# A change to a kernel

A Trainium2 kernel in raw Bass. Each change is traced through the code before it is run; then its result is given, and at the end why.

## The inputs

From the reference program:

~~~python
kernel_name = 'mk_sandwich_d2_jaxref_r8_1e5724'
~~~

The reference program's inputs, by name, type and shape:

~~~text
L0_attn_x: float32 [4, 1024, 256]
L0_attn_W: float32 [256, 768]
L0_attn_b: float32 [768]
L0_ffn_gate_W_packed: int32 [2048, 128]
L0_ffn_gate_scales: float32 [2048, 8]
L0_ffn_up_W_packed: int32 [2048, 128]
L0_ffn_up_scales: float32 [2048, 8]
L0_ffn_down_W_packed: int32 [256, 1024]
L0_ffn_down_scales: float32 [256, 64]
L1_attn_Wq: float32 [256, 256]
L1_attn_Wk: float32 [256, 256]
L1_attn_Wv: float32 [256, 256]
L1_attn_Wu: float32 [256, 256]
L1_attn_Wo: float32 [256, 256]
L1_ffn_gate_w: float32 [8, 256]
L1_ffn_gate_b: float32 [8]
L1_ffn_bias: float32 [8]
L1_ffn_w1: float32 [8, 176, 256]
L1_ffn_b1: float32 [8, 176]
L1_ffn_w2: float32 [8, 256, 176]
L1_ffn_b2: float32 [8, 256]
~~~

## The kernel

This version passes the check below. Parts that the changes do not touch are left out, as marked.

~~~python
from contextlib import ExitStack
import concourse.bass as bass
from concourse import mybir
ALU = mybir.AluOpType
ACT = mybir.ActivationFunctionType
AX_X = mybir.AxisListType.X
F32 = mybir.dt.float32
F32R = mybir.dt.float32r
I32 = mybir.dt.int32
U32 = mybir.dt.uint32
FP8 = mybir.dt.float8e4
P = 128
D = 256
KC = D // P
B = 4
TOK = 4 * 1024
NT = TOK // P
GT = 4
GW = GT * P
NG = NT // GT
ST = NT // B
MLP = 2048
FC = MLP // P
E, EH = 8, 176
MH = E * EH
MC = MH // P
HD = 16
NH = D // HD
EPS = 1e-5
CREDIT = 1
NEWTON = 3
E_BASE = 2.718281828459045
FP8_UNIT = 64.0
FRONT0 = {"A": 0, "B": NG, "C": 2 * NG, "D": 3 * NG}
UPDATE0 = {"B": 0, "C": 2 * NG, "D": 3 * NG}
G0, U0, G1, U1, O0, O1, T0, T1 = range(8)
DQ = FC
LEAD = {"B": 5, "D": 9}
def in_attention_update(g):
    return 0 if isinstance(g, int) and g == 0 else g * 2 - 1
# ... lines 41 to 44 left out
def build_program(nc, x_in, wqkv, bqkv, packed, scales, wl1, wo, w1, b1, w2, b2, gate_w, gate_b, gate_bias,
                  ident_in, mask_in, sel_in, out):
    with ExitStack() as ctx:
        def place(name, shape, dt, at):
            at = (at + 31) // 32 * 32
            size = 4
            for n in shape[1:]:
                size *= n
            assert at + size <= nc.sbuf_usable_end, (name, at + size)
            return nc.alloc_sbuf_tensor_at(name, shape, dt, offset=at), at + size
        top = nc.sbuf_base
        x, top = place("x", [P, NT, D], F32, top)
        xn, top = place("xn", [P, GT, D], F32, top)
        xh0, top = place("xh0", [P, KC, GW], F32R, top)
        xh1, top = place("xh1", [P, KC, GW], F32R, top)
        xl0, top = place("xl0", [P, KC, GW], F32R, top)
        xl1, top = place("xl1", [P, KC, GW], F32R, top)
        xh, xl = (xh0, xh1), (xl0, xl1)
        ident, top = place("ident", [P, P], F32, top)
        fstats, top = place("fstats", [P, GT, 6], F32, top)
        fmv, top = place("fmv", [P, GT, 2], F32, top)
        fvar, top = place("fvar", [P, GT], F32, top)
        frstd, top = place("frstd", [P, GT], F32, top)
        ustats, top = place("ustats", [P, GT, 6], F32, top)
        umv, top = place("umv", [P, GT, 2], F32, top)
        uvar, top = place("uvar", [P, GT], F32, top)
        urstd, top = place("urstd", [P, GT], F32, top)
        unm, top = place("unm", [P, GT], F32, top)
        neghalf, top = place("neghalf", [P, 64], F32, top)
        colsum, top = place("colsum", [P, NG, 6], F32, top)
        coltot, top = place("coltot", [P, B, 6], F32, top)
        colrn, top = place("colrn", [P, B, 4], F32, top)
        colkv, top = place("colkv", [P, B, 2], F32, top)
        colc, top = place("colc", [P, NG, 2], F32, top)
        bq, top = place("bq", [P, 6], F32, top)
        b1s, region_q = place("b1s", [P, MC], F32, top)
        qT, region_w = place("qT", [P, KC, TOK], F32, region_q)
        wch, at = place("wch", [P, KC, 4 * D], F32R, region_q)
        wcl, at = place("wcl", [P, KC, 4 * D], F32R, at)
        woh, at = place("woh", [P, KC, D], F32R, at)
        wol, at = place("wol", [P, KC, D], F32R, at)
        wcraw, at = place("wcraw", [P, KC, 5 * D], F32, region_w - KC * 5 * D * 4)
        assert at <= region_w
        sel, at = place("sel", [2 * E, MH], F32, region_q)
        selr, at = place("selr", [2 * E, MH], F32R, at)
        assert at <= region_q + 2 * KC * 4 * D * 4
        gw, at = place("gw", [P, KC, E], F32, region_w - KC * 5 * D * 4)
        gwh, at = place("gwh", [P, KC, E], F32R, at)
        gwl, at = place("gwl", [P, KC, E], F32R, at)
        gb, at = place("gb", [P, 2, E], F32, at)
        gbs, at = place("gbs", [P, E], F32, at)
        b2s, at = place("b2s", [2 * E, D], F32, at)
        b2h, at = place("b2h", [2 * E, D], F32R, at)
        b2l, at = place("b2l", [2 * E, D], F32R, at)
        score, at = place("score", [P, GT, E], F32, at)
        best, at = place("best", [P, GT, 8], F32, at)
        besti, at = place("besti", [P, GT, 8], U32, at)
        bestf, at = place("bestf", [P, GT, 8], F32, at)
        iota, at = place("iota", [P, E], F32, at)
        gap, at = place("gap", [P, GT], F32, at)
        ebase, at = place("ebase", [P, GT], F32, at)
        second, at = place("second", [P, GT], F32, at)
        denom, at = place("denom", [P, GT], F32, at)
        gate1, at = place("gate1", [P, GT], F32, at)
        gate2, at = place("gate2", [P, GT], F32, at)
        pick1, at = place("pick1", [P, GT, E], F32, at)
        pick2, at = place("pick2", [P, GT, E], F32, at)
        comb, at = place("comb", [P, GT, 2 * E], F32R, at)
        combT0, at = place("combT0", [2 * E, GW], F32R, at)
        combT1, at = place("combT1", [2 * E, GW], F32R, at)
        combT = (combT0, combT1)
        assert at <= region_w
        wah, at = place("wah", [P, KC, 3 * D], F32R, region_w)
        wal, region_f = place("wal", [P, KC, 3 * D], F32R, at)
        hid0, at = place("hid0", [P, GW], F32, region_w)
        hid1, at = place("hid1", [P, GW], F32, at)
        hh0, at = place("hh0", [P, GW], F32R, at)
        hh1, at = place("hh1", [P, GW], F32R, at)
        hl0, at = place("hl0", [P, GW], F32R, at)
        hl1, at = place("hl1", [P, GW], F32R, at)
        assert at <= region_f
        hid, hh, hl = (hid0, hid1), (hh0, hh1), (hl0, hl1)
        wfh, at = place("wfh", [P, DQ, 3, 2, P], F32R, region_f)
        wfl, region_s = place("wfl", [P, DQ, 3, 2, P], F32R, at)
        waraw, _ = place("waraw", [P, KC, 3 * D], F32, region_s - KC * 3 * D * 4)
        qh, at = place("qh", [P, KC, ST * P], F32R, region_f)
        ql, at = place("ql", [P, KC, ST * P], F32R, at)
        kvh0, at = place("kvh0", [P, 2 * D], F32R, at)
        kvh1, at = place("kvh1", [P, 2 * D], F32R, at)
        kvl0, at = place("kvl0", [P, 2 * D], F32R, at)
        kvl1, at = place("kvl1", [P, 2 * D], F32R, at)
        kvh, kvl = (kvh0, kvh1), (kvl0, kvl1)
        us, at = place("us", [P, NT, D], F32, at)
        obuf, at = place("obuf", [P, ST, D], F32, at)
        sq, at = place("sq", [P, GT, D], F32, at)
        oh, at = place("oh", [P, KC, GW], F32R, at)
        ol, at = place("ol", [P, KC, GW], F32R, at)
        state, at = place("state", [P, KC, P], F32, at)
        stateh, at = place("stateh", [P, KC, P], F32R, at)
        statel, at = place("statel", [P, KC, P], F32R, at)
        mask, at = place("mask", [P, P], F32, at)
        hsum, at = place("hsum", [P, ST * NH], F32, at)
        hrstd, at = place("hrstd", [P, ST * NH], F32, at)
        hwork, at = place("hwork", [P, ST * NH], F32, at)
        w1raw_at = region_s - KC * MH * 4
        assert at <= w1raw_at
        w1raw, _ = place("w1raw", [P, KC, MH], F32, w1raw_at)
        w2raw, _ = place("w2raw", [P, MC, D], F32, region_w)
        w1h, at = place("w1h", [P, KC, MH], F32R, region_f)
        w1l, at = place("w1l", [P, KC, MH], F32R, at)
        w2h, at = place("w2h", [P, MC, D], F32R, at)
        w2l, at = place("w2l", [P, MC, D], F32R, at)
        assert at <= w1raw_at
        pk, at = place("pk", [P, 3, P], I32, region_s)
        sc, at = place("sc", [P, 3, P], F32, at)
        code, at = place("code", [P, 3, P], I32, at)
        field, at = place("field", [P, 3, P], I32, at)
        ksb, at = place("ksb", [P, GW], F32, at)
        weight, at = place("weight", [P, 3, 2, P], F32, at)
        rT, at = place("rT", [P, KC, GW], F32, region_s)
        ry, at = place("ry", [P, GT, D], F32, at)
        ps = ctx.enter_context(nc.psum_tensor("ps", [P, 8, GW], F32))
        def token_major(bank):
            return ps[:, bank:bank + 2, :].rearrange("p b (t c) -> p (b t) c", t=2)
        tok_banks = token_major(T0)
        names = ("w1_hi w1_lo w2_hi w2_lo sel_hi rt_hi rt_lo sel_raw u_neg "
                 "waited consts x_even x_odd wa_raw pk_in sc_in wc_raw wd_raw out_stored "
                 "half_ready wa_hi wa_lo "
                 "f_stats f_mv f_var f_rstd f_xn f_turned f_hi f_lo "
                 "u_turned u_stats u_mv u_var u_rstd u_nm u_normed u_added u_scaled "
                 "proj k_copied k_done v_done q_done "
                 "dq_f dq_code dq_scale dq_w dq_hi dq_lo "
                 "col_tot col_rn col_c0 col_c "
                 "pre_ready up_ready act_done hid_ready hid_hi hid_lo down_done "
                 "acc_copied "
# ... lines 180 to 183 left out
                 ).split()
        S = {n: ctx.enter_context(nc.semaphore(n)) for n in names}
        x_loaded = (S["x_even"], S["x_odd"])
        block = ctx.enter_context(nc.Block())
        def apart(eng):
            eng.sem_inc(S["waited"], 1)
        def sequences(eng, first, last, body):
            with eng.Fori(first, last + 1) as b:
                body(b)
# ... lines 193 to 209 left out
            body(B - 1, last_b=True)
        @block.sync
        def _(sp):
            sp.dma_start(ident[:], ident_in).then_inc(S["consts"], 16)
            sp.dma_start(bq[:], bqkv).then_inc(S["consts"], 16)
            sp.dma_start(b1s[:], b1).then_inc(S["consts"], 16)
            sp.dma_start(x[:, 0:GT, :], x_in[0:GT].rearrange("t p c -> p t c")).then_inc(S["x_even"], 16)
            sp.dma_start(waraw[:], wqkv).then_inc(S["wa_raw"], 16)
            sp.dma_start(x[:, GT:2 * GT, :], x_in[GT:2 * GT].rearrange("t p c -> p t c")).then_inc(S["x_odd"], 16)
            def phase_a(b, last_b=False):
                for half in range(2):
                    g = b * 2 + half
                    if not last_b:
                        sp.wait_ge(x_loaded[half], b * 16 + 16)
                        sp.dma_start(x[:, bass.ds(g * GT + 2 * GT, GT), :],
                                     x_in[bass.ds(g * GT + 2 * GT, GT)].rearrange("t p c -> p t c")) \
                            .then_inc(x_loaded[half], 16)
                    for s in range(2):
                        step = g * 2 + s
                        sp.wait_ge(S["dq_code"], CREDIT + step)
                        sp.dma_start(pk[:], packed[bass.ds(step, 1)].rearrange("o p (m c) -> (o p) m c", m=3)) \
                            .then_inc(S["pk_in"], 16)
                        sp.wait_ge(S["dq_w"], CREDIT + step)
                        rows = scales[bass.ds(step * 8, 8)].unsqueeze(1).to_broadcast([8, 16, 3 * P])
                        sp.dma_start(sc[:].rearrange("p m c -> p (m c)"), rows).then_inc(S["sc_in"], 16)
            sequences(sp, 0, B - 2, phase_a)
            phase_a(B - 1, last_b=True)
            sp.wait_ge(S["u_scaled"], NG)
# ... lines 238 to 260 left out
        def _(pe):
            def product(dst, terms, start=True, stop=True, group_check=True):
                n = len(terms)
                for k, (ah, al, bh, bl) in enumerate(terms):
                    pe.matmul(dst, ah, bl, start=start and k == 0, stop=False, skip_group_check=not group_check)
                    pe.matmul(dst, ah, bh, start=False, stop=False, skip_group_check=not group_check)
                    last = pe.matmul(dst, al, bh, start=False, stop=stop and k == n - 1,
                                     skip_group_check=not group_check)
                return last
            def front(F, updates):
                if not (isinstance(updates, int) and updates == 0):
                    pe.wait_ge(S["u_normed"], updates)
                if not (isinstance(F, int) and F == 0):
                    pe.wait_ge(S["f_lo"], F * 2)
                pe.wait_ge(S["f_xn"], F + 1)
                for k in range(KC):
                    for t in range(GT):
                        last = pe.transpose(ps[:, T0 + k, t * P:(t + 1) * P], xn[:, t, k * P:(k + 1) * P], ident[:])
                last.then_inc(S["f_turned"], 1)
            def update_turn(updates, fronts):
                if not (isinstance(updates, int) and updates == 0):
                    pe.wait_ge(S["u_normed"], updates)
                pe.wait_ge(S["f_lo"], fronts * 2)
                for t in range(GT):
                    for k in range(KC):
                        last = pe.transpose(tok_banks[:, t, k * P:(k + 1) * P], rT[:, k, t * P:(t + 1) * P], ident[:])
                last.then_inc(S["u_turned"], 1)
            def front_ready(F):
                pe.wait_ge(S["f_hi"], F * 2 + 2)
                pe.wait_ge(S["f_lo"], F * 2 + 2)
            pe.wait_ge(S["consts"], 48)
            front(0, 0)
            pe.wait_ge(S["wa_hi"], 1)
            pe.wait_ge(S["wa_lo"], 1)
            def phase_a(b, last_b=False):
                for half in range(2):
# ... lines 297 to 300 left out
                    for n, (m, bank, reader) in enumerate(order):
# ... lines 302 to 307 left out
                        cols = slice(m * P, (m + 1) * P)
                        product(ps[:, bank, :], [(wah[:, k, cols], wal[:, k, cols], xh[half][:, k, :], xl[half][:, k, :])
                                                 for k in range(KC)]).then_inc(S["proj"], 1)
                        if n == 3 and not (last_b and half == 1):
                            front(g + 1, 0)
            sequences(pe, 0, B - 2, phase_a)
            phase_a(B - 1, last_b=True)
# ... lines 315 to 349 left out
                    last = product(ps[:, O0 + m, :], [(wfh[:, step, 2, c % 2, :], wfl[:, step, 2, c % 2, :],
                                                       hh[slot][:], hl[slot][:])], start=c == 0, stop=c == FC - 1)
                return last
            def attention_turn(g):
                pe.wait_ge(S["u_scaled"], g + 1)
                update_turn(in_attention_update(g), g + FRONT0["B"])
            def mlp_slot(g, half, c, left, prev):
                if c == 1 and prev is not None:
                    result_turn("B", prev)
                if c == 5 and left > 0:
                    attention_turn(g + 1)
                if c == 10:
                    front(g + (FRONT0["B"] + 1), g * 2 + 2 if left > 0 else 2 * NG - 1)
            attention_turn(0)
            front(FRONT0["B"], 1)
            front_ready(FRONT0["B"])
            pe.wait_ge(S["dq_hi"], DQ)
            pe.wait_ge(S["dq_lo"], CREDIT + DQ)
            run_groups(pe, LEAD["B"], FC, *hidden_layer("B", FC, mlp_pre, mlp_down, mlp_slot))
# ... lines 369 to 529 left out
            run_groups(pe, LEAD["D"], MC, *hidden_layer("D", MC, expert_pre, expert_down, expert_slot))
            result_turn("D", NG - 1, True)
        @block.scalar
        def _(act):
            def front(F, half):
                act.wait_ge(S["f_turned"], F + 1)
                for k in range(KC):
                    act.activation(xh[half][:, k, :], ps[:, T0 + k, :], ACT.Copy).then_inc(S["f_hi"], 1)
            def update(n, bank=T0):
                act.wait_ge(S["u_rstd"], n + 1)
                act.wait_ge(S["u_nm"], n + 1)
                act.wait_ge(S["u_added"], n)
                for t in range(GT):
                    last = act.activation(ry[:, t, :], token_major(bank)[:, t, :], ACT.Identity,
                                          bias=unm[:, t:t + 1], scale=urstd[:, t:t + 1])
                last.then_inc(S["u_normed"], 1)
            act.sem_inc(S["k_done"], CREDIT)
# ... lines 547 to 552 left out
            def phase_a(b, last_b=False):
                for half in range(2):
# ... lines 555 to 569 left out
                            dequant_hi(0)
                    if not (last_b and half == 1):
                        front(g + 1, 1 - half)
                    for m in range(KC):
                        act.wait_ge(S["proj"], g * 6 + (5 + m))
                        act.activation(qT[:, m, bass.ds(g * GW, GW)], ps[:, 4 + m, :], ACT.Identity,
                                       bias=bq[:, m:m + 1])
# ... lines 577 to 580 left out
            sequences(act, 0, B - 2, phase_a)
            phase_a(B - 1, last_b=True)
            def copy_acc(g, phase, n):
                act.wait_ge(S["down_done"], g * FC + FC if phase == "B" else g * MC + (NG * FC + MC))
                act.wait_ge(S["u_turned"], n)
                for m in range(KC):
                    act.activation(rT[:, m, :], ps[:, O0 + m, :], ACT.Copy).then_inc(S["acc_copied"], 1)
            def hidden_layer(phase, chunks, func, bias, slot_work):
                n0 = 0 if phase == "B" else NG * FC
                def chunk(g, half, c, left):
                    n = g * chunks + (c + n0)
                    par = (half * chunks + c) % 2
                    act.wait_ge(S["pre_ready"], n + 1)
                    act.activation(hid[par][:], ps[:, par * 2, :], func, bias=bias(c)).then_inc(S["act_done"], 1)
                    act.wait_ge(S["hid_ready"], n + 1)
                    if not (isinstance(n, int) and n < 2):
                        act.wait_ge(S["down_done"], n - 1)
                    act.activation(hh[par][:], hid[par][:], ACT.Copy).then_inc(S["hid_hi"], 1)
                return (lambda: None), chunk, slot_work
            def mlp_slot(g, half, c, left, prev):
                if c == 0 and prev is not None:
                    copy_acc(prev, "B", prev * 2 + 2)
                if c == 4 and prev is not None:
                    update(prev * 2 + 2)
                if c == 8 and left > 0:
                    update(in_attention_update(g + 1))
                if c == 12:
                    front(g + (FRONT0["B"] + 1), 1 - half)
                if c == 14 and left == 0:
                    act.wait_ge(S["wc_raw"], 32)
                    act.activation(wch[:], wcraw[:, :, 0:4 * D], ACT.Copy).then_inc(S["wc_hi"], 1)
                    act.activation(woh[:], wcraw[:, :, 4 * D:5 * D], ACT.Copy).then_inc(S["wc_hi"], 1)
            update(0)
            front(FRONT0["B"], 0)
            act.preload_act_table(ACT.Gelu_apprx_tanh)
            run_groups(act, LEAD["B"], FC, *hidden_layer("B", FC, ACT.Gelu_apprx_tanh, lambda c: 0.0, mlp_slot))
            copy_acc(NG - 1, "B", 2 * NG - 1)
            act.preload_act_table(ACT.Silu)
            def kv_u(g, t):
# ... lines 620 to 703 left out
            act.wait_ge(S["sel_raw"], 16)
            act.activation(selr[:], sel[:], ACT.Copy).then_inc(S["sel_hi"], 1)
            update(NG - 1 + UPDATE0["C"])
            run_groups(act, LEAD["D"], MC, *hidden_layer("D", MC, ACT.Silu, lambda c: b1s[:, c:c + 1], expert_slot))
            copy_acc(NG - 1, "D", NG - 1 + UPDATE0["D"])
            update(NG - 1 + UPDATE0["D"])
        @block.vector
        def _(dve):
            dve.memset(neghalf[:], -0.5).then_inc(S["half_ready"], 1)
            dve.sem_inc(S["dq_code"], CREDIT)
            dve.sem_inc(S["v_done"], CREDIT)
            dve.sem_inc(S["o_lo"], CREDIT)
            def front_stats(F, g, updates):
                dve.wait_ge(S["u_added"], updates)
                apart(dve)
                for t in range(GT):
                    last = dve.bn_stats(fstats[:, t, :], x[:, bass.ds(g * GT + t, 1), :].rearrange("p o c -> p (o c)"))
                last.then_inc(S["f_stats"], 1)
                dve.wait_ge(S["f_stats"], F + 1)
                apart(dve)
                for t in range(GT):
                    last = dve.bn_aggr(fmv[:, t, :], fstats[:, t, :])
                last.then_inc(S["f_mv"], 1)
            def front_norm(F, g):
                dve.wait_ge(S["f_rstd"], F + 1)
                dve.wait_ge(S["f_turned"], F)
                for t in range(GT):
                    last = dve.tensor_scalar(xn[:, t, :], x[:, bass.ds(g * GT + t, 1), :].rearrange("p o c -> p (o c)"),
                                             fmv[:, t, 0:1], frstd[:, t:t + 1], ALU.subtract, ALU.mult)
                last.then_inc(S["f_xn"], 1)
            def front_lo(F, half):
                for k in range(KC):
                    dve.wait_ge(S["f_hi"], F * 2 + (k + 1))
                    dve.tensor_tensor(xl[half][:, k, :], ps[:, T0 + k, :], xh[half][:, k, :].bitcast(F32),
                                      ALU.subtract).then_inc(S["f_lo"], 1)
            def update_stats(n, bank=T0):
                dve.wait_ge(S["u_turned"], n + 1)
                apart(dve)
                for t in range(GT):
                    last = dve.bn_stats(ustats[:, t, :], token_major(bank)[:, t, :])
                last.then_inc(S["u_stats"], 1)
                dve.wait_ge(S["u_stats"], n + 1)
                if not (isinstance(n, int) and n == 0):
                    dve.wait_ge(S["u_nm"], n)
                apart(dve)
                for t in range(GT):
                    last = dve.bn_aggr(umv[:, t, :], ustats[:, t, :])
                last.then_inc(S["u_mv"], 1)
            dve.wait_ge(S["x_even"], 16)
            front_stats(0, 0, 0)
            front_norm(0, 0)
            dve.wait_ge(S["wa_hi"], 1)
# ... lines 756 to 758 left out
            def phase_a(b, last_b=False):
                for half in range(2):
                    g = b * 2 + half
                    def codes(s):
                        step = g * 2 + s
                        f0 = step * 6
                        dve.wait_ge(S["sc_in"], step * 16 + 16)
                        dve.tensor_scalar(sc[:], sc[:], FP8_UNIT, None, ALU.mult).then_inc(S["dq_scale"], 1)
                        dve.wait_ge(S["pk_in"], step * 16 + 16)
                        dve.wait_ge(S["dq_w"], CREDIT + step)
                        dve.tensor_scalar(code[:], pk[:], 0x07, 2, ALU.bitwise_and, ALU.logical_shift_left) \
                            .then_inc(S["dq_f"], 1)
                        for n, (bitmask, shift) in enumerate(((0x08, 4), (0x70, 6), (0x80, 8))):
                            dve.wait_ge(S["dq_f"], f0 + (2 * n + 1))
                            dve.tensor_scalar(field[:], pk[:], bitmask, shift, ALU.bitwise_and,
                                              ALU.logical_shift_left).then_inc(S["dq_f"], 1)
                            dve.wait_ge(S["dq_f"], f0 + (2 * n + 2))
                            dve.tensor_tensor(code[:], code[:], field[:], ALU.bitwise_or) \
                                .then_inc(S["dq_f" if n < 2 else "dq_code"], 1)
                    front_next = not (last_b and half == 1)
                    if front_next:
                        gn = g + 1
# ... lines 781 to 794 left out
                    v_sum(1)
                    if front_next:
                        front_lo(gn, 1 - half)
                    codes(1)
            sequences(dve, 0, B - 2, phase_a)
            phase_a(B - 1, last_b=True)
            dve.wait_ge(S["k_done"], CREDIT + 2 * NG)
            dve.wait_ge(S["q_done"], CREDIT + 2 * NG)
            dve.wait_ge(S["v_done"], CREDIT + 2 * NG)
            sums = colsum[:].rearrange("p (b h) s -> p b h s", h=2)
            dve.tensor_tensor(coltot[:], sums[:, :, 0, :], sums[:, :, 1, :], ALU.add).then_inc(S["col_tot"], 1)
            dve.wait_ge(S["col_tot"], 1)
            dve.wait_ge(S["col_rn"], 1)
            dve.tensor_tensor(colkv[:], coltot[:, :, 4:6], colrn[:, :, 0:2], ALU.mult).then_inc(S["col_c0"], 1)
            dve.wait_ge(S["col_c0"], 1)
            factor = colc[:].rearrange("p (b h) c -> p b h c", h=2)
            for half in range(2):
                dve.tensor_tensor(factor[:, :, half, :], colkv[:], colrn[:, :, 2:4], ALU.mult).then_inc(S["col_c"], 1)
            dve.wait_ge(S["col_c"], 2)
            def scale(g, n):
                dve.wait_ge(S["u_turned"], n)
                for m in range(KC):
                    last = dve.tensor_scalar(rT[:, m, :], qT[:, m, bass.ds(g * GW, GW)],
                                             colc[:, bass.ds(g, 1), m], None, ALU.mult)
                last.then_inc(S["u_scaled"], 1)
            def hidden_layer(phase, chunks, slot_work):
                n0 = 0 if phase == "B" else NG * FC
                def chunk(g, half, c, left):
                    n = g * chunks + (c + n0)
                    par = (half * chunks + c) % 2
                    dve.wait_ge(S["act_done"], n + 1)
                    dve.wait_ge(S["up_ready"], n + 1)
                    dve.tensor_tensor(hid[par][:], hid[par][:], ps[:, par * 2 + 1, :], ALU.mult) \
                        .then_inc(S["hid_ready"], 1)
                    dve.wait_ge(S["hid_hi"], n + 1)
                    dve.tensor_tensor(hl[par][:], hid[par][:], hh[par][:].bitcast(F32), ALU.subtract) \
                        .then_inc(S["hid_lo"], 1)
                return (lambda: None), chunk, slot_work
            def mlp_slot(g, half, c, left, prev):
                if c == 3 and prev is not None:
                    update_stats(prev * 2 + 2)
                if left > 0:
                    n = g * 2 + 1
# ... lines 838 to 857 left out
                        .then_inc(S["wc_lo"], 1)
                    dve.tensor_tensor(wol[:], wcraw[:, :, 4 * D:5 * D], woh[:].bitcast(F32), ALU.subtract) \
                        .then_inc(S["wc_lo"], 1)
            scale(0, 0)
            update_stats(0)
            front_stats(FRONT0["B"], 0, 1)
            front_norm(FRONT0["B"], 0)
            front_lo(FRONT0["B"], 0)
# ... lines 866 to 919 left out
            def step(g, half, seq=None, h=None):
                first = isinstance(g, int) and g == 0
                F = g + (FRONT0["C"] + 1)
# ... lines 923 to 961 left out
            RC = 9
# ... lines 963 to 1048 left out
        def _(pool):
# ... lines 1050 to 1052 left out
            def front(F):
                pool.wait_ge(S["f_mv"], F + 1)
                pool.wait_ge(S["f_xn"], F)
                apart(pool)
                pool.tensor_scalar(fvar[:], fmv[:, :, 1], EPS, None, ALU.add).then_inc(S["f_var"], 1)
                pool.wait_ge(S["f_var"], F + 1)
                pool.tensor_tensor(frstd[:], fvar[:], neghalf[:, 0:GT], ALU.pow).then_inc(S["f_rstd"], 1)
            def update(n, g):
                pool.wait_ge(S["u_mv"], n + 1)
                apart(pool)
                pool.tensor_scalar(uvar[:], umv[:, :, 1], EPS, None, ALU.add).then_inc(S["u_var"], 1)
                pool.tensor_scalar(unm[:], umv[:, :, 0], -1.0, None, ALU.mult).then_inc(S["u_neg"], 1)
                pool.wait_ge(S["u_var"], n + 1)
                pool.tensor_tensor(urstd[:], uvar[:], neghalf[:, 0:GT], ALU.pow).then_inc(S["u_rstd"], 1)
                pool.wait_ge(S["u_neg"], n + 1)
                pool.wait_ge(S["u_rstd"], n + 1)
                pool.tensor_tensor(unm[:], unm[:], urstd[:], ALU.mult).then_inc(S["u_nm"], 1)
                pool.wait_ge(S["u_normed"], n + 1)
                apart(pool)
                xg = x[:, bass.ds(g * GT, GT), :]
                pool.tensor_tensor(xg, xg, ry[:], ALU.add).then_inc(S["u_added"], 1)
            front(0)
            def phase_a(b, last_b=False):
                for half in range(2):
                    g = b * 2 + half
                    if not (last_b and half == 1):
                        front(g + 1)
                    for s in range(2):
                        step = g * 2 + s
                        pool.wait_ge(S["dq_code"], CREDIT + step + 1)
                        pool.wait_ge(S["dq_scale"], step + 1)
                        pool.wait_ge(S["dq_lo"], CREDIT + step)
                        apart(pool)
                        low = code[:].bitcast(FP8).rearrange("p m (c e) -> p m e c", e=4)
                        for nib in range(2):
                            last = pool.tensor_tensor(weight[:, :, nib, :], low[:, :, nib, :], sc[:], ALU.mult)
                        last.then_inc(S["dq_w"], 1)
                        pool.wait_ge(S["dq_hi"], step + 1)
                        pool.tensor_tensor(wfl[:, bass.ds(step, 1)].rearrange("p o m n c -> p (o m n c)"),
                                           weight[:].rearrange("p m n c -> p (m n c)"),
                                           wfh[:, bass.ds(step, 1)].bitcast(F32).rearrange("p o m n c -> p (o m n c)"),
                                           ALU.subtract).then_inc(S["dq_lo"], 1)
            sequences(pool, 0, B - 2, phase_a)
            phase_a(B - 1, last_b=True)
            pool.wait_ge(S["col_tot"], 1)
            pool.tensor_tensor(colrn[:], coltot[:, :, 0:4], neghalf[:, 0:4 * B].rearrange("p (b s) -> p b s", b=B),
                               ALU.pow).then_inc(S["col_rn"], 1)
            update(0, 0)
            front(FRONT0["B"])
            def phase_b(b, last_b=False):
                for half in range(2):
                    g = b * 2 + half
                    last_g = last_b and half == 1
# ... lines 1106 to 1155 left out
def kernel(L0_attn_x, L0_attn_W, L0_attn_b, L0_ffn_gate_W_packed, L0_ffn_gate_scales, L0_ffn_up_W_packed,
# ... lines 1157 to 1172 left out
    arrays = {
# ... lines 1174 to 1189 left out
        "sel_in": np.tile(np.repeat(np.eye(E), EH, axis=1), (2, 1)).astype(np.float32),
# ... lines 1191 to 1193 left out
    args = [nc.dram_tensor(n, v.shape, mybir.dt.from_np(v.dtype), kind="ExternalInput").ap() for n, v in arrays.items()]
    out = nc.dram_tensor("out", (NT, P, D), F32, kind="ExternalOutput").ap()
# ... lines 1196 to 1200 left out
~~~

## The check

Each version is built for the chip and then run in the instruction-level simulator with its race detector on. The run must end, and the outputs must be finite and agree with the reference within bounds. A version can fail by a data race, a semaphore race, a deadlock, NaN or inf, wrong values, a read of memory that it has not written, or a refusal by the build. The simulator fills memory that was never written with NaN and refuses most reads of bytes that still belong to an earlier tile.

## Change 1, to the kernel above

~~~diff
--- before.py
+++ after.py
@@ -60,6 +60,8 @@
         xl0, top = place("xl0", [P, KC, GW], F32R, top)
         xl1, top = place("xl1", [P, KC, GW], F32R, top)
         xh, xl = (xh0, xh1), (xl0, xl1)
+        rT_first, _ = place("rT_first", [P, KC, GW], F32, top - 2 * KC * GW * 4)
+        ry_first, _ = place("ry_first", [P, GT, D], F32, top - 4 * KC * GW * 4)
         ident, top = place("ident", [P, P], F32, top)
         fstats, top = place("fstats", [P, GT, 6], F32, top)
         fmv, top = place("fmv", [P, GT, 2], F32, top)
@@ -155,8 +157,11 @@
         w2h, at = place("w2h", [P, MC, D], F32R, at)
         w2l, at = place("w2l", [P, MC, D], F32R, at)
         assert at <= w1raw_at
-        pk, at = place("pk", [P, 3, P], I32, region_s)
-        sc, at = place("sc", [P, 3, P], F32, at)
+        pk0, at = place("pk0", [P, 3, P], I32, region_s)
+        pk1, at = place("pk1", [P, 3, P], I32, at)
+        sc0, at = place("sc0", [P, 3, P], F32, at)
+        sc1, at = place("sc1", [P, 3, P], F32, at)
+        pk, sc = (pk0, pk1), (sc0, sc1)
         code, at = place("code", [P, 3, P], I32, at)
         field, at = place("field", [P, 3, P], I32, at)
         ksb, at = place("ksb", [P, GW], F32, at)
@@ -168,12 +173,12 @@
             return ps[:, bank:bank + 2, :].rearrange("p b (t c) -> p (b t) c", t=2)
         tok_banks = token_major(T0)
         names = ("w1_hi w1_lo w2_hi w2_lo sel_hi rt_hi rt_lo sel_raw u_neg "
-                 "waited consts x_even x_odd wa_raw pk_in sc_in wc_raw wd_raw out_stored "
+                 "waited consts x_even x_odd wa_raw pk_even pk_odd sc_even sc_odd wc_raw wd_raw out_stored "
                  "half_ready wa_hi wa_lo "
                  "f_stats f_mv f_var f_rstd f_xn f_turned f_hi f_lo "
                  "u_turned u_stats u_mv u_var u_rstd u_nm u_normed u_added u_scaled "
                  "proj k_copied k_done v_done q_done "
-                 "dq_f dq_code dq_scale dq_w dq_hi dq_lo "
+                 "dq_f dq_code dq_w dq_hi dq_lo "
                  "col_tot col_rn col_c0 col_c "
                  "pre_ready up_ready act_done hid_ready hid_hi hid_lo down_done "
                  "acc_copied "
@@ -184,6 +189,8 @@
                  ).split()
         S = {n: ctx.enter_context(nc.semaphore(n)) for n in names}
         x_loaded = (S["x_even"], S["x_odd"])
+        pk_loaded = (S["pk_even"], S["pk_odd"])
+        sc_loaded = (S["sc_even"], S["sc_odd"])
         block = ctx.enter_context(nc.Block())
         def apart(eng):
             eng.sem_inc(S["waited"], 1)
@@ -210,12 +217,19 @@
             body(B - 1, last_b=True)
         @block.sync
         def _(sp):
+            def load_step(step, s):
+                sp.dma_start(pk[s][:], packed[bass.ds(step, 1)].rearrange("o p (m c) -> (o p) m c", m=3)) \
+                    .then_inc(pk_loaded[s], 16)
+                rows = scales[bass.ds(step * 8, 8)].unsqueeze(1).to_broadcast([8, 16, 3 * P])
+                sp.dma_start(sc[s][:].rearrange("p m c -> p (m c)"), rows).then_inc(sc_loaded[s], 16)
+            sp.dma_start(x[:, 0:GT, :], x_in[0:GT].rearrange("t p c -> p t c")).then_inc(S["x_even"], 16)
+            sp.dma_start(waraw[:], wqkv).then_inc(S["wa_raw"], 16)
             sp.dma_start(ident[:], ident_in).then_inc(S["consts"], 16)
             sp.dma_start(bq[:], bqkv).then_inc(S["consts"], 16)
             sp.dma_start(b1s[:], b1).then_inc(S["consts"], 16)
-            sp.dma_start(x[:, 0:GT, :], x_in[0:GT].rearrange("t p c -> p t c")).then_inc(S["x_even"], 16)
-            sp.dma_start(waraw[:], wqkv).then_inc(S["wa_raw"], 16)
             sp.dma_start(x[:, GT:2 * GT, :], x_in[GT:2 * GT].rearrange("t p c -> p t c")).then_inc(S["x_odd"], 16)
+            for s in range(2):
+                load_step(s, s)
             def phase_a(b, last_b=False):
                 for half in range(2):
                     g = b * 2 + half
@@ -224,14 +238,12 @@
                         sp.dma_start(x[:, bass.ds(g * GT + 2 * GT, GT), :],
                                      x_in[bass.ds(g * GT + 2 * GT, GT)].rearrange("t p c -> p t c")) \
                             .then_inc(x_loaded[half], 16)
-                    for s in range(2):
-                        step = g * 2 + s
-                        sp.wait_ge(S["dq_code"], CREDIT + step)
-                        sp.dma_start(pk[:], packed[bass.ds(step, 1)].rearrange("o p (m c) -> (o p) m c", m=3)) \
-                            .then_inc(S["pk_in"], 16)
-                        sp.wait_ge(S["dq_w"], CREDIT + step)
-                        rows = scales[bass.ds(step * 8, 8)].unsqueeze(1).to_broadcast([8, 16, 3 * P])
-                        sp.dma_start(sc[:].rearrange("p m c -> p (m c)"), rows).then_inc(S["sc_in"], 16)
+                    if not (last_b and half == 1):
+                        for s in range(2):
+                            step = g * 2 + s
+                            sp.wait_ge(S["dq_w"], step + (CREDIT + 1))
+                            apart(sp)
+                            load_step(step + 2, s)
             sequences(sp, 0, B - 2, phase_a)
             phase_a(B - 1, last_b=True)
             sp.wait_ge(S["u_scaled"], NG)
@@ -277,17 +289,20 @@
                     for t in range(GT):
                         last = pe.transpose(ps[:, T0 + k, t * P:(t + 1) * P], xn[:, t, k * P:(k + 1) * P], ident[:])
                 last.then_inc(S["f_turned"], 1)
-            def update_turn(updates, fronts):
+            def update_turn(updates, fronts, src=rT):
                 if not (isinstance(updates, int) and updates == 0):
                     pe.wait_ge(S["u_normed"], updates)
                 pe.wait_ge(S["f_lo"], fronts * 2)
                 for t in range(GT):
                     for k in range(KC):
-                        last = pe.transpose(tok_banks[:, t, k * P:(k + 1) * P], rT[:, k, t * P:(t + 1) * P], ident[:])
+                        last = pe.transpose(tok_banks[:, t, k * P:(k + 1) * P], src[:, k, t * P:(t + 1) * P], ident[:])
                 last.then_inc(S["u_turned"], 1)
             def front_ready(F):
                 pe.wait_ge(S["f_hi"], F * 2 + 2)
                 pe.wait_ge(S["f_lo"], F * 2 + 2)
+            def attention_turn(g, src=rT):
+                pe.wait_ge(S["u_scaled"], g + 1)
+                update_turn(in_attention_update(g), g + FRONT0["B"], src)
             pe.wait_ge(S["consts"], 48)
             front(0, 0)
             pe.wait_ge(S["wa_hi"], 1)
@@ -308,6 +323,8 @@
                         cols = slice(m * P, (m + 1) * P)
                         product(ps[:, bank, :], [(wah[:, k, cols], wal[:, k, cols], xh[half][:, k, :], xl[half][:, k, :])
                                                  for k in range(KC)]).then_inc(S["proj"], 1)
+                        if n == 1 and last_b and half == 1:
+                            attention_turn(0, rT_first)
                         if n == 3 and not (last_b and half == 1):
                             front(g + 1, 0)
             sequences(pe, 0, B - 2, phase_a)
@@ -350,9 +367,6 @@
                     last = product(ps[:, O0 + m, :], [(wfh[:, step, 2, c % 2, :], wfl[:, step, 2, c % 2, :],
                                                        hh[slot][:], hl[slot][:])], start=c == 0, stop=c == FC - 1)
                 return last
-            def attention_turn(g):
-                pe.wait_ge(S["u_scaled"], g + 1)
-                update_turn(in_attention_update(g), g + FRONT0["B"])
             def mlp_slot(g, half, c, left, prev):
                 if c == 1 and prev is not None:
                     result_turn("B", prev)
@@ -360,7 +374,6 @@
                     attention_turn(g + 1)
                 if c == 10:
                     front(g + (FRONT0["B"] + 1), g * 2 + 2 if left > 0 else 2 * NG - 1)
-            attention_turn(0)
             front(FRONT0["B"], 1)
             front_ready(FRONT0["B"])
             pe.wait_ge(S["dq_hi"], DQ)
@@ -535,12 +548,12 @@
                 act.wait_ge(S["f_turned"], F + 1)
                 for k in range(KC):
                     act.activation(xh[half][:, k, :], ps[:, T0 + k, :], ACT.Copy).then_inc(S["f_hi"], 1)
-            def update(n, bank=T0):
+            def update(n, bank=T0, dst=ry):
                 act.wait_ge(S["u_rstd"], n + 1)
                 act.wait_ge(S["u_nm"], n + 1)
                 act.wait_ge(S["u_added"], n)
                 for t in range(GT):
-                    last = act.activation(ry[:, t, :], token_major(bank)[:, t, :], ACT.Identity,
+                    last = act.activation(dst[:, t, :], token_major(bank)[:, t, :], ACT.Identity,
                                           bias=unm[:, t:t + 1], scale=urstd[:, t:t + 1])
                 last.then_inc(S["u_normed"], 1)
             act.sem_inc(S["k_done"], CREDIT)
@@ -570,6 +583,8 @@
                             dequant_hi(0)
                     if not (last_b and half == 1):
                         front(g + 1, 1 - half)
+                    else:
+                        update(0, dst=ry_first)
                     for m in range(KC):
                         act.wait_ge(S["proj"], g * 6 + (5 + m))
                         act.activation(qT[:, m, bass.ds(g * GW, GW)], ps[:, 4 + m, :], ACT.Identity,
@@ -581,17 +596,18 @@
             sequences(act, 0, B - 2, phase_a)
             phase_a(B - 1, last_b=True)
             def copy_acc(g, phase, n):
+                scale = FP8_UNIT * FP8_UNIT if phase == "B" else 1.0
                 act.wait_ge(S["down_done"], g * FC + FC if phase == "B" else g * MC + (NG * FC + MC))
                 act.wait_ge(S["u_turned"], n)
                 for m in range(KC):
-                    act.activation(rT[:, m, :], ps[:, O0 + m, :], ACT.Copy).then_inc(S["acc_copied"], 1)
-            def hidden_layer(phase, chunks, func, bias, slot_work):
+                    act.activation(rT[:, m, :], ps[:, O0 + m, :], ACT.Copy, scale=scale).then_inc(S["acc_copied"], 1)
+            def hidden_layer(phase, chunks, func, bias, scale, slot_work):
                 n0 = 0 if phase == "B" else NG * FC
                 def chunk(g, half, c, left):
                     n = g * chunks + (c + n0)
                     par = (half * chunks + c) % 2
                     act.wait_ge(S["pre_ready"], n + 1)
-                    act.activation(hid[par][:], ps[:, par * 2, :], func, bias=bias(c)).then_inc(S["act_done"], 1)
+                    act.activation(hid[par][:], ps[:, par * 2, :], func, bias=bias(c), scale=scale).then_inc(S["act_done"], 1)
                     act.wait_ge(S["hid_ready"], n + 1)
                     if not (isinstance(n, int) and n < 2):
                         act.wait_ge(S["down_done"], n - 1)
@@ -610,10 +626,9 @@
                     act.wait_ge(S["wc_raw"], 32)
                     act.activation(wch[:], wcraw[:, :, 0:4 * D], ACT.Copy).then_inc(S["wc_hi"], 1)
                     act.activation(woh[:], wcraw[:, :, 4 * D:5 * D], ACT.Copy).then_inc(S["wc_hi"], 1)
-            update(0)
             front(FRONT0["B"], 0)
             act.preload_act_table(ACT.Gelu_apprx_tanh)
-            run_groups(act, LEAD["B"], FC, *hidden_layer("B", FC, ACT.Gelu_apprx_tanh, lambda c: 0.0, mlp_slot))
+            run_groups(act, LEAD["B"], FC, *hidden_layer("B", FC, ACT.Gelu_apprx_tanh, lambda c: 0.0, FP8_UNIT, mlp_slot))
             copy_acc(NG - 1, "B", 2 * NG - 1)
             act.preload_act_table(ACT.Silu)
             def kv_u(g, t):
@@ -704,13 +719,12 @@
             act.wait_ge(S["sel_raw"], 16)
             act.activation(selr[:], sel[:], ACT.Copy).then_inc(S["sel_hi"], 1)
             update(NG - 1 + UPDATE0["C"])
-            run_groups(act, LEAD["D"], MC, *hidden_layer("D", MC, ACT.Silu, lambda c: b1s[:, c:c + 1], expert_slot))
+            run_groups(act, LEAD["D"], MC, *hidden_layer("D", MC, ACT.Silu, lambda c: b1s[:, c:c + 1], 1.0, expert_slot))
             copy_acc(NG - 1, "D", NG - 1 + UPDATE0["D"])
             update(NG - 1 + UPDATE0["D"])
         @block.vector
         def _(dve):
             dve.memset(neghalf[:], -0.5).then_inc(S["half_ready"], 1)
-            dve.sem_inc(S["dq_code"], CREDIT)
             dve.sem_inc(S["v_done"], CREDIT)
             dve.sem_inc(S["o_lo"], CREDIT)
             def front_stats(F, g, updates):
@@ -749,6 +763,28 @@
                 for t in range(GT):
                     last = dve.bn_aggr(umv[:, t, :], ustats[:, t, :])
                 last.then_inc(S["u_mv"], 1)
+            def scale(g, n, dst=rT):
+                dve.wait_ge(S["u_turned"], n)
+                for m in range(KC):
+                    last = dve.tensor_scalar(dst[:, m, :], qT[:, m, bass.ds(g * GW, GW)],
+                                             colc[:, bass.ds(g, 1), m], None, ALU.mult)
+                last.then_inc(S["u_scaled"], 1)
+            def column_factors(b0, b1, done):
+                dve.wait_ge(S["k_done"], CREDIT + 4 * b1)
+                dve.wait_ge(S["q_done"], CREDIT + 4 * b1)
+                dve.wait_ge(S["v_done"], CREDIT + 4 * b1)
+                sums = colsum[:].rearrange("p (b h) s -> p b h s", h=2)[:, b0:b1]
+                dve.tensor_tensor(coltot[:, b0:b1], sums[:, :, 0, :], sums[:, :, 1, :], ALU.add).then_inc(S["col_tot"], 1)
+                dve.wait_ge(S["col_tot"], done)
+                dve.wait_ge(S["col_rn"], done)
+                dve.tensor_tensor(colkv[:, b0:b1], coltot[:, b0:b1, 4:6], colrn[:, b0:b1, 0:2], ALU.mult) \
+                    .then_inc(S["col_c0"], 1)
+                dve.wait_ge(S["col_c0"], done)
+                factor = colc[:].rearrange("p (b h) c -> p b h c", h=2)[:, b0:b1]
+                for half in range(2):
+                    dve.tensor_tensor(factor[:, :, half, :], colkv[:, b0:b1], colrn[:, b0:b1, 2:4], ALU.mult) \
+                        .then_inc(S["col_c"], 1)
+                dve.wait_ge(S["col_c"], done * 2)
             dve.wait_ge(S["x_even"], 16)
             front_stats(0, 0, 0)
             front_norm(0, 0)
@@ -761,20 +797,21 @@
                     g = b * 2 + half
                     def codes(s):
                         step = g * 2 + s
-                        f0 = step * 6
-                        dve.wait_ge(S["sc_in"], step * 16 + 16)
-                        dve.tensor_scalar(sc[:], sc[:], FP8_UNIT, None, ALU.mult).then_inc(S["dq_scale"], 1)
-                        dve.wait_ge(S["pk_in"], step * 16 + 16)
+                        f0 = step * 4
+                        dve.wait_ge(pk_loaded[s], g * 16 + 16)
+                        dve.tensor_scalar(field[:], pk[s][:], 0xF0, 4, ALU.bitwise_and, ALU.logical_shift_left) \
+                            .then_inc(S["dq_f"], 1)
+                        dve.wait_ge(S["dq_f"], f0 + 1)
                         dve.wait_ge(S["dq_w"], CREDIT + step)
-                        dve.tensor_scalar(code[:], pk[:], 0x07, 2, ALU.bitwise_and, ALU.logical_shift_left) \
+                        dve.scalar_tensor_tensor(code[:], pk[s][:], 0x0F, field[:], ALU.bitwise_and, ALU.bitwise_or) \
                             .then_inc(S["dq_f"], 1)
-                        for n, (bitmask, shift) in enumerate(((0x08, 4), (0x70, 6), (0x80, 8))):
-                            dve.wait_ge(S["dq_f"], f0 + (2 * n + 1))
-                            dve.tensor_scalar(field[:], pk[:], bitmask, shift, ALU.bitwise_and,
-                                              ALU.logical_shift_left).then_inc(S["dq_f"], 1)
-                            dve.wait_ge(S["dq_f"], f0 + (2 * n + 2))
-                            dve.tensor_tensor(code[:], code[:], field[:], ALU.bitwise_or) \
-                                .then_inc(S["dq_f" if n < 2 else "dq_code"], 1)
+                        dve.wait_ge(S["dq_f"], f0 + 2)
+                        dve.tensor_scalar(field[:], code[:], 0x707, 2, ALU.bitwise_and, ALU.logical_shift_left) \
+                            .then_inc(S["dq_f"], 1)
+                        dve.tensor_scalar(code[:], code[:], 0x808, 4, ALU.bitwise_and, ALU.logical_shift_left) \
+                            .then_inc(S["dq_f"], 1)
+                        dve.wait_ge(S["dq_f"], f0 + 4)
+                        dve.tensor_tensor(code[:], code[:], field[:], ALU.bitwise_or).then_inc(S["dq_code"], 1)
                     front_next = not (last_b and half == 1)
                     if front_next:
                         gn = g + 1
@@ -795,28 +832,16 @@
                     v_sum(1)
                     if front_next:
                         front_lo(gn, 1 - half)
+                    else:
+                        update_stats(0)
                     codes(1)
+                    if last_b and half == 0:
+                        column_factors(0, 1, 1)
+                        dve.wait_ge(S["proj"], 42)
+                        scale(0, 0, rT_first)
             sequences(dve, 0, B - 2, phase_a)
             phase_a(B - 1, last_b=True)
-            dve.wait_ge(S["k_done"], CREDIT + 2 * NG)
-            dve.wait_ge(S["q_done"], CREDIT + 2 * NG)
-            dve.wait_ge(S["v_done"], CREDIT + 2 * NG)
-            sums = colsum[:].rearrange("p (b h) s -> p b h s", h=2)
-            dve.tensor_tensor(coltot[:], sums[:, :, 0, :], sums[:, :, 1, :], ALU.add).then_inc(S["col_tot"], 1)
-            dve.wait_ge(S["col_tot"], 1)
-            dve.wait_ge(S["col_rn"], 1)
-            dve.tensor_tensor(colkv[:], coltot[:, :, 4:6], colrn[:, :, 0:2], ALU.mult).then_inc(S["col_c0"], 1)
-            dve.wait_ge(S["col_c0"], 1)
-            factor = colc[:].rearrange("p (b h) c -> p b h c", h=2)
-            for half in range(2):
-                dve.tensor_tensor(factor[:, :, half, :], colkv[:], colrn[:, :, 2:4], ALU.mult).then_inc(S["col_c"], 1)
-            dve.wait_ge(S["col_c"], 2)
-            def scale(g, n):
-                dve.wait_ge(S["u_turned"], n)
-                for m in range(KC):
-                    last = dve.tensor_scalar(rT[:, m, :], qT[:, m, bass.ds(g * GW, GW)],
-                                             colc[:, bass.ds(g, 1), m], None, ALU.mult)
-                last.then_inc(S["u_scaled"], 1)
+            column_factors(1, B, 2)
             def hidden_layer(phase, chunks, slot_work):
                 n0 = 0 if phase == "B" else NG * FC
                 def chunk(g, half, c, left):
@@ -858,8 +883,6 @@
                         .then_inc(S["wc_lo"], 1)
                     dve.tensor_tensor(wol[:], wcraw[:, :, 4 * D:5 * D], woh[:].bitcast(F32), ALU.subtract) \
                         .then_inc(S["wc_lo"], 1)
-            scale(0, 0)
-            update_stats(0)
             front_stats(FRONT0["B"], 0, 1)
             front_norm(FRONT0["B"], 0)
             front_lo(FRONT0["B"], 0)
@@ -1057,7 +1080,7 @@
                 pool.tensor_scalar(fvar[:], fmv[:, :, 1], EPS, None, ALU.add).then_inc(S["f_var"], 1)
                 pool.wait_ge(S["f_var"], F + 1)
                 pool.tensor_tensor(frstd[:], fvar[:], neghalf[:, 0:GT], ALU.pow).then_inc(S["f_rstd"], 1)
-            def update(n, g):
+            def update(n, g, result=ry):
                 pool.wait_ge(S["u_mv"], n + 1)
                 apart(pool)
                 pool.tensor_scalar(uvar[:], umv[:, :, 1], EPS, None, ALU.add).then_inc(S["u_var"], 1)
@@ -1070,7 +1093,12 @@
                 pool.wait_ge(S["u_normed"], n + 1)
                 apart(pool)
                 xg = x[:, bass.ds(g * GT, GT), :]
-                pool.tensor_tensor(xg, xg, ry[:], ALU.add).then_inc(S["u_added"], 1)
+                pool.tensor_tensor(xg, xg, result[:], ALU.add).then_inc(S["u_added"], 1)
+            def column_rn(b0, b1, done):
+                pool.wait_ge(S["col_tot"], done)
+                pool.tensor_tensor(colrn[:, b0:b1], coltot[:, b0:b1, 0:4],
+                                   neghalf[:, 0:4 * (b1 - b0)].rearrange("p (b s) -> p b s", s=4),
+                                   ALU.pow).then_inc(S["col_rn"], 1)
             front(0)
             def phase_a(b, last_b=False):
                 for half in range(2):
@@ -1078,27 +1106,28 @@
                     if not (last_b and half == 1):
                         front(g + 1)
                     for s in range(2):
+                        if last_b and half == 1 and s == 1:
+                            update(0, 0, ry_first)
                         step = g * 2 + s
-                        pool.wait_ge(S["dq_code"], CREDIT + step + 1)
-                        pool.wait_ge(S["dq_scale"], step + 1)
+                        pool.wait_ge(S["dq_code"], step + 1)
+                        pool.wait_ge(sc_loaded[s], g * 16 + 16)
                         pool.wait_ge(S["dq_lo"], CREDIT + step)
                         apart(pool)
                         low = code[:].bitcast(FP8).rearrange("p m (c e) -> p m e c", e=4)
                         for nib in range(2):
-                            last = pool.tensor_tensor(weight[:, :, nib, :], low[:, :, nib, :], sc[:], ALU.mult)
+                            last = pool.tensor_tensor(weight[:, :, nib, :], low[:, :, nib, :], sc[s][:], ALU.mult)
                         last.then_inc(S["dq_w"], 1)
                         pool.wait_ge(S["dq_hi"], step + 1)
                         pool.tensor_tensor(wfl[:, bass.ds(step, 1)].rearrange("p o m n c -> p (o m n c)"),
                                            weight[:].rearrange("p m n c -> p (m n c)"),
                                            wfh[:, bass.ds(step, 1)].bitcast(F32).rearrange("p o m n c -> p (o m n c)"),
                                            ALU.subtract).then_inc(S["dq_lo"], 1)
+                    if last_b and half == 0:
+                        column_rn(0, 1, 1)
             sequences(pool, 0, B - 2, phase_a)
             phase_a(B - 1, last_b=True)
-            pool.wait_ge(S["col_tot"], 1)
-            pool.tensor_tensor(colrn[:], coltot[:, :, 0:4], neghalf[:, 0:4 * B].rearrange("p (b s) -> p b s", b=B),
-                               ALU.pow).then_inc(S["col_rn"], 1)
-            update(0, 0)
             front(FRONT0["B"])
+            column_rn(1, B, 2)
             def phase_b(b, last_b=False):
                 for half in range(2):
                     g = b * 2 + half
~~~

### Trace

1. Hunks in the diff's order.
- `rT_first` and `ry_first` are placed over earlier buffers at `top - 2 * KC * GW * 4` and `top - 4 * KC * GW * 4`.
- `pk` and `sc` become pairs. `dq_scale`, `pk_in` and `sc_in` go, and `pk_even/odd` and `sc_even/odd` come.
- sync: loads are reordered, two steps are prefetched, and later loads wait on `dq_w`.
- tensor: `attention_turn(0, rT_first)` moves into the last group of phase A (banks T0, T1).
- scalar: `update(0, dst=ry_first)` moves into group 7. `copy_acc` and the hidden activation gain `scale`.
- vector: `dq_code` loses its credit. `codes` is rewritten. `column_factors` runs twice. `scale(0)` and `update_stats(0)` move earlier.
- gpsimd: `update(0, 0, ry_first)` moves before step 15. `column_rn(0, 1, 1)` comes after group 6, and `column_rn(1, B, 2)` comes after `front(FRONT0["B"])`.

2. Overlays. KC*GW*4 = 4096 bytes, and the four buffers xh0, xh1, xl0, xl1 end at `top`. So `rT_first` is xl0 and `ry_first` is xh0, 4096 bytes each. Group 7 uses half 1, that is xh1 and xl1. Is xl0 free when `scale(0, 0, rT_first)` writes? `dve.wait_ge(S["proj"], 42)` is 7 groups of 6 products, so group 6 has been multiplied. This closes.

3. Space. Taken from the base: up to xl1 is 53248, ident 53760, the small buffers to b1s 54956, qT 54976 to 87744, wah/wal to 100032, wfh/wfl to 198336 = `region_s`. After it: pk pair 3072, sc pair 3072, code 1536, field 1536, ksb 2048, weight 3072, together 14336, giving 212672. The Trainium skill (SBUF) gives about 208 KiB usable, 212992. That leaves 320 bytes minus whatever the base holds. The exact base is not printed, so a small doubt remains, but the sum fits the figure.

4. Loads. For s=0, group 0 uses the preamble load: `pk_loaded[0]` = 16, and `g * 16 + 16` = 16. The sync loop at step 0 waits `dq_w` >= 2, which is the credit plus step 0's multiply, then loads step 2 into slot 0. At step 13 it waits for 15 and loads step 15. Group 7 loads nothing. The multiply follows `dq_code`, so both readers of the slot are done. This closes.

5. Codes. Old result: bits 0-2 to 2-4, 3 to 7, 4-6 to 10-12, 7 to 15. New: `0xF0` << 4 gives bits 8-11, OR with `0x0F`; `0x707` << 2 gives 2-4 and 10-12; `0x808` << 4 gives 7 and 15. The results are equal. The counts are four `dq_f` per step, f0 = step*4, with waits at +1, +2, +4. Could the third and fourth operations clash, since one reads `code` and the next overwrites it in place? VectorE is strict FIFO and the Trainium skill (VectorE) describes a pipeline flush between operations, but calls it no data-visibility fence. Its warning concerns read-after-write, and those pairs have waits. No fault is shown here, though this overwrite has no wait before it.

6. Scaling. The weights are 64 times smaller: the gate is restored by `scale=FP8_UNIT` before Gelu; up and down leave 1/4096, restored by `FP8_UNIT * FP8_UNIT` in `copy_acc`. Phase D passes 1.0. Values agree.

7. First column block. `column_factors(0, 1, 1)` waits for 1 + 4 = 5 on `k_done`, `q_done`, `v_done`, the totals after groups 0 and 1. Vector increments `col_tot` to 1. Gpsimd reaches `column_rn(0, 1, 1)` after step 13, whose codes vector issued before `column_factors`, so `col_rn` becomes 1. Scalar's group 6 work is partly left out, but no printed line of it waits on this block. This passes.

8. Moved attention turn. PE in group 7, after n == 1, waits `u_scaled` >= 1 (vector, end of group 6) and `f_lo` >= 16 (fronts 0 to 7). It writes T0, T1. Vector `update_stats(0)` reads them, gpsimd `update` computes `urstd` and `unm`, scalar `update(0, dst=ry_first)` reads them, and gpsimd adds. Scalar's dequant of step 14 comes before its update, and its q reads wait for products 5 and 6, after all the k and v ones, so no cycle appears here. Next writer of xh0 is front 8, behind `u_added` >= 1 through `front_stats(FRONT0["B"], 0, 1)`.

9. Second column block. Vector after `phase_a(B - 1, last_b=True)` runs `column_factors(1, B, 2)`. It waits for 17 on the three done semaphores, which scalar and vector reach. It adds, making `col_tot` 2, then `dve.wait_ge(S["col_rn"], done)` with done = 2. Who makes `col_rn` 2? Only gpsimd `column_rn(1, B, 2)`. On gpsimd the order after phase A is now `front(FRONT0["B"])` and then `column_rn(1, B, 2)`.

10. What does that front need? FRONT0["B"] = NG = 8, so `pool.wait_ge(S["f_mv"], F + 1)` wants 9. `f_mv` is incremented once per `front_stats`. Front 0 gives 1. Groups 0 to 6 compute fronts 1 to 7, guarded by `front_next`, which is false at `last_b and half == 1`. The count is 8. The ninth comes from `front_stats(FRONT0["B"], 0, 1)`, which stands on vector after `column_factors(1, B, 2)`.

11. Could a left-out line give the ninth earlier? The printed block between the column call and that front holds definitions (`hidden_layer`, `mlp_slot`), and the left-out part lies inside `mlp_slot`, called only later. In the phase A left-out lines, the printed `if front_next:` and `gn = g + 1` serve fronts up to 7; an extra increment would also upset the count the old version needed for front 8. In the old order gpsimd raised `col_rn` before `front(FRONT0["B"])`, so the same waits were met.

12. The cycle is closed: vector holds at `col_rn` >= 2, gpsimd holds at `f_mv` >= 9, and each increment stands behind the other's wait in a queue executed in order. PE then stops at `front(8, 1)` for `f_xn` >= 9, and scalar at `f_turned` >= 9. No timing avoids it.

13. Weighing. The tight space sum and the immediate of `scalar_tensor_tensor` are small doubts about the build. The overlays and counts hold up to the end of phase A. The cycle between `column_factors(1, B, 2)` and gpsimd's `front(FRONT0["B"])` is met on every schedule, so the forecast is a deadlock at the passage from phase A to phase B.

Verdict before the run: it deadlocks (chance of passing: 3 in 100).

### Result

The version deadlocked.

~~~text
DeadlockException: Deadlock detected!
simulate(): machine quiescent with 32 timeline(s) still parked — deadlock:
  core 0 I-289: parked on SemWait { wait: SyncWait { sync_type: semaphore, id: 140, ant_name: Some("u_scaled"), wait_mode: sem_ge_imm, wait_value: Some(8), wait_reg: None }, receive_overhead_ns: 0 }
  core 0 I-4606: parked on SemWait { wait: SyncWait { sync_type: semaphore, id: 129, ant_name: Some("f_turned"), wait_mode: sem_ge_imm, wait_value: Some(9), wait_reg: None }, receive_overhead_ns: 8 }
  core 0 I-597: parked on SemWait { wait: SyncWait { sync_type: semaphore, id: 128, ant_name: Some("f_xn"), wait_mode: sem_ge_imm, wait_value: Some(9), wait_reg: None }, receive_overhead_ns: 29 }
[cut]
~~~

## Trying a fix

Step 12 found this cycle. Tensor's `f_xn` >= 9 and scalar's `f_turned` >= 9 are its predicted stops, and sync's `u_scaled` >= 8 waits behind them. Raising `col_rn` to 2 before gpsimd's `front(FRONT0["B"])` restores the old order.

~~~diff
--- before.py
+++ after.py
@@ -1127,6 +1127,6 @@
             sequences(pool, 0, B - 2, phase_a)
             phase_a(B - 1, last_b=True)
+            column_rn(1, B, 2)
             front(FRONT0["B"])
-            column_rn(1, B, 2)
             def phase_b(b, last_b=False):
                 for half in range(2):
~~~

Gpsimd now waits only for `col_tot` >= 2, which vector raises before its own wait on `col_rn`. Vector can then reach `front_stats(FRONT0["B"], 0, 1)` and raise `f_mv` to 9. No count or address changes. The run got past the build, so the space doubt is gone. What remains is a race or wrong value around `rT_first`, `ry_first` or the rescaled weights that the stop hid, partly in left-out lines. Chance of passing: 85 in 100.

The patched version passed the check.

The run confirms that the swapped order ends the deadlock and that nothing the stop hid fails the check; the patched version was not run on a chip. The patch cures the fault and keeps every part of the change. It gives up no overlap, since vector raises `f_mv` to 9 only after its wait for `col_rn`. By the code, vector's `column_factors(1, B, 2)` could instead follow `front_stats(FRONT0["B"], 0, 1)`.

## Why change 1 failed

The rule comes from the code: each engine's stream meets its waits in order, so two streams stop for good when each missing increment stands behind the other's wait. Before the change gpsimd raised `col_rn` ahead of `update(0, 0)` and `front(FRONT0["B"])`, which protected vector's wait. A chip would hang too (not run), since these are ordinary semaphore waits.

The trace in hindsight. The forecast was right. Steps 9 to 12 decided it, and they hold. The printed messages name only waits behind the cycle, not those on `col_rn` and `f_mv`; the patch, which changes only the order of these two gpsimd calls, bears the cycle out. The first result settles that the build took the `scalar_tensor_tensor` immediate and the space. The tensor engine, waiting for `f_xn` at 9, had already passed `u_normed` >= 1, so the moved attention turn of step 8 had got through scalar's update. Step 8's remark that products 5 and 6 follow the k and v ones rested on the left-out `order`, and step 7 left part of scalar's group 6 open; the run got past both. The trace named no second fault, and the patched version showed none.

To carry over. When a handshake between two engines is split and one half is moved past another handshake of the same two engines, write both queues side by side and check that the two increments do not each stand behind the other's wait. One of them may; where every awaited count has its increments, a deadlock needs a closed ring, which can also run through more than two engines.
